# A change to a kernel

A Trainium2 kernel in raw Bass for eight cores. Each change is traced through the code before it is run; then its result is given, and at the end why.

## The inputs

The reference program's inputs, by name, type and shape, before any split over the cores:

~~~text
L0_attn_hidden_states: float32 [4, 2048, 2048]
L0_attn_Wq: float32 [2048, 2048]
L0_attn_bq: float32 [2048]
L0_attn_Wk: float32 [512, 2048]
L0_attn_bk: float32 [512]
L0_attn_Wv: float32 [512, 2048]
L0_attn_bv: float32 [512]
L0_attn_Wo: float32 [2048, 2048]
L0_ffn_down_w: float32 [2048, 1024]
L0_ffn_down_b: float32 [1024]
L0_ffn_up_w: float32 [1024, 2048]
L0_ffn_up_b: float32 [2048]
L0_ffn_router_w: float32 [2048, 8]
L0_ffn_router_b: float32 [8]
L0_ffn_shared_w1: float32 [1024, 1024]
L0_ffn_shared_b1: float32 [1024]
L0_ffn_shared_w2: float32 [1024, 1024]
L0_ffn_shared_b2: float32 [1024]
L0_ffn_core_w: float32 [2048, 2048]
L0_ffn_core_b: float32 [2048]
L0_ffn_e0_w1: float32 [1024, 1024]
L0_ffn_e0_b1: float32 [1024]
L0_ffn_e0_w2: float32 [1024, 1024]
L0_ffn_e0_b2: float32 [1024]
L0_ffn_e1_w1: float32 [1024, 2048]
L0_ffn_e1_b1: float32 [2048]
L0_ffn_e1_w2: float32 [2048, 1024]
L0_ffn_e1_b2: float32 [1024]
L0_ffn_e2_w1: float32 [1024, 3072]
L0_ffn_e2_b1: float32 [3072]
L0_ffn_e2_w2: float32 [3072, 1024]
L0_ffn_e2_b2: float32 [1024]
L0_ffn_e3_w1: float32 [1024, 4096]
L0_ffn_e3_b1: float32 [4096]
L0_ffn_e3_w2: float32 [4096, 1024]
L0_ffn_e3_b2: float32 [1024]
L0_ffn_e4_w1: float32 [1024, 1024]
L0_ffn_e4_b1: float32 [1024]
L0_ffn_e4_w2: float32 [1024, 1024]
L0_ffn_e4_b2: float32 [1024]
L0_ffn_e5_w1: float32 [1024, 2048]
L0_ffn_e5_b1: float32 [2048]
L0_ffn_e5_w2: float32 [2048, 1024]
L0_ffn_e5_b2: float32 [1024]
L0_ffn_e6_w1: float32 [1024, 3072]
L0_ffn_e6_b1: float32 [3072]
L0_ffn_e6_w2: float32 [3072, 1024]
L0_ffn_e6_b2: float32 [1024]
L0_ffn_e7_w1: float32 [1024, 4096]
L0_ffn_e7_b1: float32 [4096]
L0_ffn_e7_w2: float32 [4096, 1024]
L0_ffn_e7_b2: float32 [1024]
~~~

## The kernel

This version passes the check below.

~~~python
import numpy as np
import ml_dtypes
import concourse.bass as bass
import concourse.mybir as mybir
from concourse.bass_utils import run_bass_kernel_spmd
F32 = mybir.dt.float32
BF16 = mybir.dt.bfloat16
I32 = mybir.dt.int32
AF = mybir.ActivationFunctionType
ALU = mybir.AluOpType
AX = mybir.AxisListType
HID = 2048
T = 1024
L = 1024
NE = 8
HE = [1024, 2048, 3072, 4096, 1024, 2048, 3072, 4096]
NCH = [h // 128 for h in HE]
CH_BASE = np.cumsum([0] + NCH).tolist()
NCH_TOT = sum(NCH)
EPS_ATTN = 1e-6
EPS_LN = 1e-5
CAP = [448, 320, 256, 192, 448, 320, 256, 192]
STRIDE = 1032
GROUPS = [(e, g) for e in range(NE) for g in range(HE[e] // 1024)]
NG = len(GROUPS)
WQ0, WO0, DN0, SW1, CO0 = 2, 6, 10, 12, 13
EX0 = 17
SW2 = EX0 + 2 * NG
UP0 = SW2 + 1
NBLK = UP0 + 2
class Count:
    def __init__(self, handle):
        self.h = handle
        self.v = 0
class Lane:
    def __init__(self, count):
        self.count = count
        self.q = []
        self.seen = {}
    def after(self, *toks):
        for tok in toks:
            if tok is None:
                continue
            c, val = tok
            if self.seen.get(id(c), 0) >= val:
                continue
            self.seen[id(c)] = val
            self.q.append(lambda eng, h=c.h, val=val: eng.wait_ge(h, val))
    def do(self, fn, *toks):
        self.after(*toks)
        self.q.append(fn)
    def step(self, fn, *toks):
        self.after(*toks)
        c = self.count
        c.v += 1
        self.q.append(lambda eng, h=c.h: fn(eng).then_inc(h, 1))
        return (c, c.v)
    def dma(self, c, out, in_, *toks):
        self.after(*toks)
        c.v += 16
        self.q.append(lambda eng, h=c.h: eng.dma_start(out, in_).then_inc(h, 16))
        return (c, c.v)
    def branch(self, count):
        kept = (self.q, self.seen, self.count)
        self.q, self.seen, self.count = [], dict(self.seen), count
        return kept
    def join(self, kept, flag):
        body = self.q
        self.q, self.seen, self.count = kept
        def run_if(eng):
            reg = eng.value_load(flag)
            with eng.If(reg > 0):
                for it in body:
                    it(eng)
        self.q.append(run_if)
    def run(self, eng):
        for it in self.q:
            it(eng)
def build_nc():
    C = CAP
    nc = bass.Bass("TRN2", target_bir_lowering=False,
                   detect_race_conditions=False)
    def din(name, shape, dt=F32):
        return nc.dram_tensor(name, list(shape), dt, kind="ExternalInput")
    wts = din("wts", (NBLK, 4, 128, 2048))
    x4 = din("x4", (4, 4, 128, 2048))
    bq_t = din("bq_t", (128, 16))
    bk_b = din("bk_b", (128, 512))
    bv_b = din("bv_b", (128, 512))
    down_b_t = din("down_b_t", (128, 8))
    up_b_t = din("up_b_t", (128, 16))
    core_b_t = din("core_b_t", (128, 16))
    b1_t = din("b1_t", (128, NCH_TOT + 8))
    b2all = din("b2all", (9, L))
    rw32 = din("rw32", (128, 512))
    rb_b = din("rb_b", (128, 64))
    cst_f = din("cst_f", (128, 488))
    cst_h = din("cst_h", (128, 384), BF16)
    sel_h = din("sel_h", (48, 2048), BF16)
    out = nc.dram_tensor("out", [HID, T], F32, kind="ExternalOutput")
    xg = nc.dram_tensor("xg", [NE * STRIDE, L], BF16, kind="Internal")
    yd = nc.dram_tensor("yd", [NE * STRIDE, L], F32, kind="Internal")
    import contextlib
    stx = contextlib.ExitStack()
    def sb(name, shape, dt):
        return stx.enter_context(nc.sbuf_tensor(name, list(shape), dt))
    def cnt(name):
        return Count(stx.enter_context(nc.semaphore(name)))
    bank = [stx.enter_context(nc.psum_tensor(f"bk{i}", [128, 512], F32))
            for i in range(8)]
    bankh = [b.bitcast(BF16) for b in bank]
    rA = sb("rA", (128, 16384), F32)
    rB = sb("rB", (128, 8192), F32)
    rC = sb("rC", (128, 8192), F32)
    rD = sb("rD", (128, 4096), F32)
    rE = sb("rE", (128, 4096), F32)
    rS = sb("rS", (128, 4096), F32)
    ms = sb("ms", (128, 6144), F32)
    smx = sb("smx", (128, 528), F32)
    def hv(t):
        return t[:].bitcast(BF16)
    slot = {
        "A0": hv(rA)[:, 0:8192], "A1": hv(rA)[:, 8192:16384],
        "A2": hv(rA)[:, 16384:24576], "A3": hv(rA)[:, 24576:32768],
        "B0": hv(rB)[:, 0:8192], "B1": hv(rB)[:, 8192:16384],
        "C0": hv(rC)[:, 0:8192], "C1": hv(rC)[:, 8192:16384],
        "D": hv(rD), "E": hv(rE), "S": hv(rS),
    }
    cin = {k: [cnt(f"c{k}_{q}") for q in range(4)] for k in slot}
    bqs = sb("bqs", (128, 16), F32)
    dbs = sb("dbs", (128, 8), F32)
    ubs = sb("ubs", (128, 16), F32)
    cbs = sb("cbs", (128, 16), F32)
    bsum = sb("bsum", (128, 16), F32)
    b1s = sb("b1s", (128, NCH_TOT + 8), F32)
    rbb = sb("rbb", (128, 64), F32)
    cf = sb("cf", (128, 488), F32)
    ch = sb("ch", (128, 384), BF16)
    epsc = sb("epsc", (128, 1), F32)
    wc = sb("wc", (128, 256), BF16)
    gat = sb("gat", (128, 16), F32)
    slt = sb("slt", (128, 16), I32)
    flg = sb("flg", (128, 1), I32)
    matf = cf[:, 0:128]
    selr = cf[:, 128:136]
    w8c = cf[:, 136:200]
    nct = cf[:, 200:264]
    sbase = cf[:, 264:336]
    capc = cf[:, 336:344]
    wct = cf[:, 344:472]
    idb = ch[:, 0:128]
    trib = ch[:, 128:256]
    oneb = ch[:, 256:384]
    kvaug = hv(smx)[:, 0:520]
    ksel = hv(smx)[:, 520:776]
    rws = smx[:, 0:512]
    def msl(a, n=512):
        return ms[:, a:a + n]
    cPE, cAC, cDV, cPO = cnt("cPE"), cnt("cAC"), cnt("cDV"), cnt("cPO")
    c_ld = cnt("c_ld")
    c_zf = cnt("c_zf")
    c_sel = cnt("c_sel")
    c_rw = cnt("c_rw")
    c_xr = [cnt(f"c_xr{i}") for i in range(4)]
    c_sc = cnt("c_sc")
    c_lx = [cnt(f"c_lx{i}") for i in range(4)]
    c_ys = [cnt(f"c_ys{i}") for i in range(4)]
    c_ga = [cnt(f"c_ga{i}") for i in range(2)]
    c_rr = cnt("c_rr")
    c_out = cnt("c_out")
    pe, ac, dv, po, sp = Lane(cPE), Lane(cAC), Lane(cDV), Lane(cPO), Lane(None)
    def load(name, blk, *free):
        po.after(*free)
        return [po.dma(cin[name][q], slot[name][:, q * 2048:(q + 1) * 2048],
                       wts.ap()[blk, q]) for q in range(4)]
    bfree = [None] * 8
    def mm(o, lt, r, a, z, skip=False):
        return lambda e: e.matmul(o, lt, r, start=a, stop=z,
                                  skip_group_check=skip)
    def tp(o, i, idn):
        return lambda e: e.transpose(o, i, idn)
    def act(o, i, f, bias=None, scale=None):
        kw = {}
        if bias is not None:
            kw["bias"] = bias
        if scale is not None:
            kw["scale"] = scale
        return lambda e: e.activation(o, i, f, **kw)
    def tt(o, a, b, op):
        return lambda e: e.tensor_tensor(o, a, b, op)
    def ts(o, a, s1, s2, o1, o2=None):
        if o2 is None:
            return lambda e: e.tensor_scalar(o, a, s1, None, o1)
        return lambda e: e.tensor_scalar(o, a, s1, s2, o1, o2)
    def stt(o, a, s, b, o1, o2):
        return lambda e: e.scalar_tensor_tensor(o, a, s, b, o1, o2)
    def cp(o, i):
        return lambda e: e.tensor_copy(o, i)
    def mset(o, val):
        return lambda e: e.memset(o, val)
    wk, xb, wv = [], [[], [], [], []], []
    for q in range(4):
        cs = slice(q * 2048, (q + 1) * 2048)
        wk.append(po.dma(cin["D"][q], slot["D"][:, cs], wts.ap()[0, q]))
        xb[2].append(po.dma(cin["A2"][q], slot["A2"][:, cs], x4.ap()[2, q]))
        wv.append(po.dma(cin["E"][q], slot["E"][:, cs], wts.ap()[1, q]))
    for b in (3, 0, 1):
        for q in range(4):
            cs = slice(q * 2048, (q + 1) * 2048)
            xb[b].append(po.dma(cin[f"A{b}"][q], slot[f"A{b}"][:, cs],
                                x4.ap()[b, q]))
    bkb, bvb = msl(0), msl(512)
    for s_, d_ in [(bk_b, bkb), (bv_b, bvb), (bq_t, bqs[:]), (down_b_t, dbs[:]),
                   (up_b_t, ubs[:]), (core_b_t, cbs[:]), (b1_t, b1s[:]),
                   (rb_b, rbb[:]), (cst_f, cf[:]), (cst_h, ch[:])]:
        t_ld = sp.dma(c_ld, d_, s_.ap())
    sel = ms[0:48, 4096:5120].bitcast(BF16)
    t_sel = sp.dma(c_sel, sel, sel_h.ap())
    zy = rC[:, 0:1024]
    zt = hv(rC)[:, 0:1024]
    dv.do(mset(epsc[:, 0:1], EPS_LN))
    t_zm = dv.step(mset(zy, 0.0))
    for e in range(NE):
        for r0 in range(0, C[e], 128):
            t_zf = sp.dma(c_zf, xg.ap()[e * STRIDE + r0:e * STRIDE + r0 + 128, :],
                          zt, t_zm)
    skr = [hv(rB)[:, i * 512:(i + 1) * 512] for i in range(8)]
    vr = [hv(rB)[:, 4096 + i * 520:4096 + (i + 1) * 520] for i in range(8)]
    ones4d = hv(rB)[:, 4096:4096 + 8 * 520].rearrange(
        "p (s g c) -> p s g c", g=4, c=130)[:, :, :, 128:130]
    t_one = dv.step(mset(ones4d, 1.0))
    t1 = [msl(1024), msl(1536)]
    t2 = [msl(2048), msl(2560)]
    t3 = [msl(3072), msl(3584)]
    t_sk = [None] * 16
    t_kv = [None] * 16
    t3_tok = [None, None]
    t2_tok = [None, None]
    def kv_evict(s, kb, vb, tk, tv):
        i = s % 2
        ring_free = t_kv[s - 8] if s >= 8 else None
        dv.after(t_ld)
        a = dv.step(tt(t1[i], bank[kb][:], bkb, ALU.add), tk)
        bfree[kb] = a
        m = dv.step(ts(t2[i], t1[i], 0.0, None, ALU.min), a, t2_tok[i])
        x = ac.step(act(t3[i], t2[i], AF.Exp), m, t3_tok[i])
        t2_tok[i] = x
        vd = vr[s % 8].rearrange("p (g c) -> p g c", c=130)[:, :, 0:128]
        v = dv.step(tt(vd, bank[vb][:].rearrange("p (g c) -> p g c", c=128),
                       bvb.rearrange("p (g c) -> p g c", c=128), ALU.add),
                    tv, ring_free, t_one)
        bfree[vb] = v
        t_sk[s] = dv.step(stt(skr[s % 8], t1[i], 0.0, t3[i], ALU.max, ALU.add),
                          x)
        t3_tok[i] = t_sk[s]
    def kv_state(s):
        pe.after(t_sk[s])
        if s == 0:
            pe.after(bfree[6], bfree[7])
        for g in range(4):
            f = mm(bank[6 + g // 2][:, (g % 2) * 130:(g % 2) * 130 + 129],
                   skr[s % 8][:, g * 128:(g + 1) * 128],
                   vr[s % 8][:, g * 130:g * 130 + 129],
                   s == 0 and g % 2 == 0, s == 15, True)
            if g == 3:
                t_kv[s] = pe.step(f)
            else:
                pe.do(f)
    xs = lambda b, jc, s: slot[f"A{b}"][:, jc * 512 + s * 128:
                                        jc * 512 + s * 128 + 128]
    wkc = lambda jc: slot["D"][:, jc * 512:(jc + 1) * 512]
    wvc = lambda jc: slot["E"][:, jc * 512:(jc + 1) * 512]
    tks, tvs = [None] * 4, [None] * 4
    for q in range(4):
        for wsl, wt, b0, tt_ in ((wkc, wk, 0, tks), (wvc, wv, 4, tvs)):
            pe.after(wt[q], xb[2][q])
            for s in range(4):
                for jc in range(4 * q, 4 * q + 4):
                    f = mm(bank[b0 + s][:], xs(2, jc, s), wsl(jc),
                           jc == 0, jc == 15)
                    if jc == 15:
                        tt_[s] = pe.step(f)
                    else:
                        pe.do(f)
    t_x2done = tvs[3]
    for s in range(4):
        kv_evict(s, s, 4 + s, tks[s], tvs[s])
    kv_next = 0
    t_x3done = None
    for n, b in enumerate((3, 0, 1)):
        pe.after(*xb[b])
        for s4 in range(4):
            s = 4 + 4 * n + s4
            kb = 2 * (s % 3)
            toks = []
            for wsl, bi in ((wkc, kb), (wvc, kb + 1)):
                pe.after(bfree[bi])
                for jc in range(16):
                    f = mm(bank[bi][:], xs(b, jc, s4), wsl(jc), jc == 0, jc == 15)
                    if jc == 15:
                        toks.append(pe.step(f))
                    else:
                        pe.do(f)
            kv_evict(s, kb, kb + 1, toks[0], toks[1])
            while kv_next <= s - 3:
                kv_state(kv_next)
                kv_next += 1
            if s == 7:
                t_x3done = toks[1]
    t_kvw = toks[1]
    sp.after(t_x2done)
    for e in range(NE):
        for r0 in range(C[e], STRIDE, 128):
            m = min(128, STRIDE - r0)
            t_zf = sp.dma(c_zf, yd.ap()[e * STRIDE + r0:e * STRIDE + r0 + m, :],
                          zy[0:m, :])
    QS = ["S", "A2", "A3", "C1"]
    wq = [None] * 4
    wq[0] = load("S", WQ0)
    wq[3] = load("C1", WQ0 + 3)
    wq[1] = load("A2", WQ0 + 1, t_x2done)
    wq[2] = load("A3", WQ0 + 2, t_x3done)
    OS = ["D", "E", "S", "B0"]
    wo = [None] * 4
    wo[0] = load("D", WO0, t_kvw)
    wo[1] = load("E", WO0 + 1, t_kvw)
    sq = lambda th, h: slot[f"B{th}"][:, h * 512:(h + 1) * 512]
    at = lambda th, h: slot[f"C{th}"][:, h * 512:(h + 1) * 512]
    rdn = [ms[0:48, 5120:5376].bitcast(BF16), ms[0:48, 5376:5632].bitcast(BF16)]
    rcp = ms[0:16, 5632:6144]
    bcs = [msl(0), msl(512)]
    dv.do(mset(ms[0:48, 5120:5632], 0.0))
    t_sq = [[None] * 16, [None] * 16]
    t_rd = [None, None]
    t_bcs = [None, None]
    t_ksel = None
    def kv_finish():
        for g in range(4):
            c = dv.step(cp(kvaug[:, g * 130:g * 130 + 129],
                           bank[6 + g // 2][:, (g % 2) * 130:(g % 2) * 130 + 129]),
                        t_kv[15])
        z = dv.step(mset(ksel, 0.0))
        bfree[6] = bfree[7] = c
        dv.after(z, c)
        for h in range(16):
            g = h // 4
            k = dv.step(cp(ksel[:, 17 * h:17 * h + 1],
                           kvaug[:, g * 130 + 128:g * 130 + 129]))
        return k
    def den_mm(th, h):
        pe.after(t_sq[th][h], t_ksel)
        if h == 0:
            pe.after(bfree[6 + th])
        f = mm(bank[6 + th][0:16, :], ksel[:, h * 16:h * 16 + 16], sq(th, h),
               h == 0, h == 15)
        return pe.step(f)
    def rden(th, tok):
        a = dv.step(ts(rcp, bank[6 + th][0:16, :], EPS_ATTN, None, ALU.add), tok)
        bfree[6 + th] = a
        b = dv.step(lambda e: e.reciprocal(rcp, rcp), a)
        c = dv.step(cp(rdn[th][0:16, :], rcp), b)
        t_rd[th] = dv.step(tt(rdn[th][32:48, :], rcp, rdn[th][0:16, :],
                              ALU.subtract), c)
    def attn_head(th, h):
        b = pe.step(mm(bank[5][:], sel[:, h * 128:(h + 1) * 128], rdn[th],
                       True, True), t_rd[th], t_sel, bfree[5])
        n = pe.step(mm(bank[4][:], kvaug[:, (h // 4) * 130:(h // 4) * 130 + 128],
                       sq(th, h), True, True), bfree[4])
        c = ac.step(act(bcs[h % 2], bank[5][:], AF.Copy), b, t_bcs[h % 2])
        bfree[5] = c
        t = dv.step(tt(at(th, h), bank[4][:], bcs[h % 2], ALU.mult), n, c, t_zf,
                    q_last[3])
        bfree[4] = t_bcs[h % 2] = t
        return n, t
    t_at = [[None] * 16, [None] * 16]
    t1_tok = [None, None]
    q_last = [None] * 4
    nq = 0
    for th in range(2):
        for f_ in range(16):
            bi = nq % 3
            i = nq % 2
            blk = f_ // 4
            pe.after(bfree[bi], wq[blk][f_ % 4], *xb[th])
            for jc in range(16):
                f = mm(bank[bi][:],
                       slot[QS[blk]][:, (f_ % 4) * 2048 + jc * 128:
                                     (f_ % 4) * 2048 + jc * 128 + 128],
                       slot[f"A{th}"][:, jc * 512:(jc + 1) * 512],
                       jc == 0, jc == 15)
                if jc == 15:
                    tq = pe.step(f)
                else:
                    pe.do(f)
            if th == 1 and f_ % 4 == 3:
                q_last[blk] = tq
            if th == 0 and f_ == 0:
                while kv_next < 16:
                    kv_state(kv_next)
                    kv_next += 1
                t_ksel = kv_finish()
            r = ac.step(act(t1[i], bank[bi][:], AF.Relu, bias=bqs[:, f_:f_ + 1]),
                        tq, t1_tok[i], t3_tok[i])
            m = dv.step(ts(t2[i], bank[bi][:], bqs[:, f_:f_ + 1], 0.0, ALU.add,
                           ALU.min), r, t2_tok[i])
            bfree[bi] = m
            x = ac.step(act(t3[i], t2[i], AF.Exp), m, t3_tok[i])
            t2_tok[i] = x
            ring_free = t_kv[15]
            t_sq[th][f_] = dv.step(tt(sq(th, f_), t1[i], t3[i], ALU.add), x,
                                   ring_free)
            t1_tok[i] = t3_tok[i] = t_sq[th][f_]
            nq += 1
            if f_ >= 2:
                td = den_mm(th, f_ - 2)
            if th == 1 and f_ >= 1:
                t_at[0][f_ - 1] = attn_head(0, f_ - 1)
        if th == 0:
            pend = [14, 15]
            for h in pend:
                td = den_mm(0, h)
            rden(0, td)
    t_at[0][15] = attn_head(0, 15)
    for h in (14, 15):
        td = den_mm(1, h)
    rden(1, td)
    t_qdone = tq
    wo[2] = load("S", WO0 + 2, q_last[0])
    wo[3] = load("B0", WO0 + 3, t_at[0][15][0], t_kv[15])
    y1 = lambda th, oc: rA[:, th * 8192 + oc * 512:th * 8192 + oc * 512 + 512]
    x2b = lambda th, oc: slot[f"B{1 - th}"][:, oc * 512:(oc + 1) * 512]
    gx2 = lambda th, oc: slot[f"C{th}"][:, oc * 512:(oc + 1) * 512]
    xr = [[rA[:, 12288 + i * 512:12288 + (i + 1) * 512] for i in range(4)],
          [msl(1024 + i * 512) for i in range(4)]]
    S1 = [rA[:, 14336:14848], msl(4096)]
    S2 = [rA[:, 14848:15360], msl(4608)]
    sqt = [msl(3072), msl(3584)]
    mean, rstd = msl(0), msl(512)
    tmp = [msl(5120), msl(5632)]
    t_sqt = [t3_tok[0], t3_tok[1]]
    t_xr = [None] * 4
    t_stat = [None, None]
    t_x2 = [[None] * 16, [None] * 16]
    t_x2b = [[None] * 16, [None] * 16]
    t_gx2 = [[None] * 16, [None] * 16]
    t_tmp = [None, None]
    t_mr = None
    wo_done = [[None] * 4, [None] * 4]
    def ln_stats(s1, s2, toks, after_mean):
        a = pe.step(mm(bank[6][:], matf, s1, True, True), bfree[6], *toks)
        b = pe.step(mm(bank[7][:], matf, s2, True, True), bfree[7])
        c = dv.step(cp(mean, bank[6][:]), a, after_mean)
        d = dv.step(tt(rstd, mean, mean, ALU.mult), c)
        e = dv.step(tt(rstd, bank[7][:], rstd, ALU.subtract), b, d)
        bfree[6], bfree[7] = c, e
        f = ac.step(act(rstd, rstd, AF.Sqrt, bias=epsc[:, 0:1]), e)
        return dv.step(lambda en: en.reciprocal(rstd, rstd), f), b
    def ln1_tile(th, oc):
        i = oc % 2
        a = dv.step(tt(tmp[i], y1(th, oc), mean, ALU.subtract), t_stat[th],
                    t_tmp[i])
        b = dv.step(tt(y1(th, oc), tmp[i], rstd, ALU.mult), a)
        t_tmp[i] = b
        t_x2[th][oc] = b
        t_x2b[th][oc] = ac.step(act(x2b(th, oc), y1(th, oc), AF.Copy), b,
                                wo_done[1][3] if th == 1 else t_at[1][15][0])
        t_gx2[th][oc] = ac.step(act(gx2(th, oc), y1(th, oc), AF.Gelu),
                                wo_done[th][3])
    nw = 0
    ys2 = [None, None]
    for th in range(2):
        for oc in range(16):
            bi = nw % 3
            blk = oc // 4
            i = oc % 2
            rb = oc % 4
            xtok = sp.dma(c_xr[rb], xr[th][rb],
                          x4.ap()[th, oc // 4, :, (oc % 4) * 512:(oc % 4) * 512 + 512],
                          t_xr[rb], q_last[2] if th == 0 else None,
                          t1_tok[0], t1_tok[1], t2_tok[0], t2_tok[1])
            pe.after(bfree[bi], wo[blk][oc % 4])
            for fc in range(16):
                if oc == 0:
                    pe.after(t_at[th][fc][1])
                f = mm(bank[bi][:],
                       slot[OS[blk]][:, (oc % 4) * 2048 + fc * 128:
                                     (oc % 4) * 2048 + fc * 128 + 128],
                       at(th, fc), fc == 0, fc == 15)
                if fc == 15:
                    tw = pe.step(f)
                else:
                    pe.do(f)
            if oc % 4 == 3:
                wo_done[th][blk] = tw
            ty = dv.step(tt(y1(th, oc), bank[bi][:], xr[th][rb], ALU.add), tw, xtok)
            bfree[bi] = t_xr[rb] = ty
            tq2 = ac.step(act(sqt[i], y1(th, oc), AF.Square), ty, t_sqt[i])
            if oc == 0:
                q0 = tq2
            elif oc == 1:
                s1t = dv.step(tt(S1[th], y1(th, 0), y1(th, 1), ALU.add), ty)
                s2t = dv.step(tt(S2[th], sqt[0], sqt[1], ALU.add), q0, tq2)
                t_sqt = [s2t, s2t]
            else:
                s1t = dv.step(tt(S1[th], S1[th], y1(th, oc), ALU.add), ty, s1t)
                s2t = dv.step(tt(S2[th], S2[th], sqt[i], ALU.add), tq2, s2t)
                t_sqt[i] = s2t
            nw += 1
            if th == 0:
                t_at[1][oc] = attn_head(1, oc)
            elif oc == 0:
                t_stat[0], _ = ln_stats(S1[0], S2[0], ys2[0], t_at[1][15][1])
            else:
                ln1_tile(0, oc - 1)
        ys2[th] = (s1t, s2t)
    ln1_tile(0, 15)
    dn = [load("D", DN0, wo_done[1][0]), load("E", DN0 + 1, wo_done[1][1])]
    t_rw = sp.dma(c_rw, rws, rw32.ap(), t_at[1][15][0])
    lgt = [msl(1024), msl(1536)]
    t_lg = [None, None]
    t_lgm = [None] * 8
    def router(th):
        pe.after(bfree[5], t_rw)
        for jc in range(16):
            q = jc % 4
            f = mm(bank[5][32 * q:32 * q + 32, :], rws[:, jc * 32:(jc + 1) * 32],
                   y1(th, jc), jc < 4, jc >= 12)
            pe.after(t_x2[th][jc])
            tr = pe.step(f)
        t_lg[th] = dv.step(cp(lgt[th], bank[5][:]), tr)
        bfree[5] = t_lg[th]
    def logits(th):
        if th == 0:
            pe.after(bfree[4])
        for k in range(4):
            ti = 4 * th + k
            t_lgm[ti] = pe.step(mm(bank[4][:, ti * 8:(ti + 1) * 8],
                                   lgt[th][:, k * 128:(k + 1) * 128], selr,
                                   ti == 0, ti == 7, True), t_lg[th])
    gT = lambda th, lc: slot["S"][:, th * 4096 + lc * 512:
                                  th * 4096 + (lc + 1) * 512]
    t_gT = [[None] * 8, [None] * 8]
    dn_last = [None, None]
    nd = 0
    def down_tile(th, lc):
        nonlocal nd
        bi = nd % 3
        blk = lc // 4
        pe.after(bfree[bi], dn[blk][lc % 4])
        for jc in range(16):
            pe.after(t_x2b[th][jc])
            f = mm(bank[bi][:],
                   slot["DE"[blk]][:, (lc % 4) * 2048 + jc * 128:
                                   (lc % 4) * 2048 + jc * 128 + 128],
                   x2b(th, jc), jc == 0, jc == 15)
            if jc == 15:
                td = pe.step(f)
            else:
                pe.do(f)
        dn_last[blk] = td
        t_gT[th][lc] = ac.step(act(gT(th, lc), bank[bi][:], AF.Gelu,
                                   bias=dbs[:, lc:lc + 1]), td,
                               wo_done[1][2])
        bfree[bi] = t_gT[th][lc]
        nd += 1
        return td
    grow = lambda ti: hv(ms)[:, ti * 1024:(ti + 1) * 1024]
    t_gr = [None] * 8
    def grow_tile(ti):
        th, k = ti // 4, ti % 4
        bi = 6 + ti % 2
        pe.after(bfree[bi])
        for lc in range(8):
            t = pe.step(tp(bankh[bi][:, lc * 128:(lc + 1) * 128],
                           gT(th, lc)[:, k * 128:(k + 1) * 128], idb),
                        t_gT[th][lc])
        t_gr[ti] = dv.step(cp(grow(ti), bankh[bi][:]), t, t_lgm[7],
                           t_tmp[0], t_tmp[1])
        bfree[bi] = t_gr[ti]
    router(0)
    for lc in range(2):
        down_tile(0, lc)
    t_stat[1], _ = ln_stats(S1[1], S2[1], ys2[1], t_tmp[1])
    for oc in range(16):
        ln1_tile(1, oc)
    logits(0)
    for lc in range(2, 8):
        t_d0 = down_tile(0, lc)
    router(1)
    sw1 = load("B1", SW1, t_d0)
    down_tile(1, 4)
    logits(1)
    for lc in (5, 6, 7):
        down_tile(1, lc)
    co = [None] * 4
    co[0] = load("E", CO0, dn_last[1])
    def r3(a):
        return a.rearrange("p (t e) -> p t e", e=8)
    def rt(i):
        return ms[:, 5120 + i * 64:5184 + i * 64]
    def bc(a):
        return a.unsqueeze(2).to_broadcast((128, 8, 8))
    lg, e1, mk1, lg2, mk2, wk_, pr, Mf = [rt(i) for i in range(8)]
    sl = ms[:, 5632:5704]
    m1 = ms[:, 5704:5712]
    m2 = ms[:, 5712:5720]
    mx = ms[:, 5720:5728]
    sm = ms[:, 5728:5736]
    p1 = ms[:, 5736:5744]
    t_e = ms[:, 5744:5752]
    sf = ms[:, 5752:5768]
    ov = ms[:, 5768:5776]
    ovm = ms[:, 5776:5777]
    M9 = ms[:, 5780:5816].bitcast(BF16)
    cM = ms[:, 5816:5852].bitcast(BF16)
    cMf = ms[:, 5860:5932]
    def d1(fn, *toks):
        nonlocal t_r
        t_r = dv.step(fn, t_r, *toks)
        return t_r
    t_r = None
    def red(o, a, op):
        return lambda e: e.tensor_reduce(o, r3(a), AX.X, op)
    def routing():
        nonlocal t_r
        d1(tt(lg, bank[4][:, 0:64], rbb[:], ALU.add), t_lgm[7], t_tmp[0], t_tmp[1])
        bfree[4] = t_r
        d1(tt(lg, lg, nct, ALU.add))
        d1(red(m1, lg, ALU.max))
        d1(tt(r3(e1), r3(lg), bc(m1), ALU.is_ge))
        d1(tt(wk_, e1, w8c, ALU.mult))
        d1(red(mx, wk_, ALU.max))
        d1(tt(r3(mk1), r3(wk_), bc(mx), ALU.is_equal))
        d1(stt(lg2, mk1, -1e30, lg, ALU.mult, ALU.add))
        d1(red(m2, lg2, ALU.max))
        d1(tt(r3(e1), r3(lg2), bc(m2), ALU.is_ge))
        d1(tt(wk_, e1, w8c, ALU.mult))
        d1(red(mx, wk_, ALU.max))
        d1(tt(r3(mk2), r3(wk_), bc(mx), ALU.is_equal))
        d1(tt(r3(pr), r3(lg), bc(m1), ALU.subtract))
        x = ac.step(act(pr, pr, AF.Exp), t_r)
        a = dv.step(tt(t_e, m2, m1, ALU.subtract))
        x2 = ac.step(act(t_e, t_e, AF.Exp), a)
        d1(tt(Mf, mk1, mk2, ALU.add))
        d1(mset(cMf, 0.0))
        for t in range(1, 9):
            d1(tt(cMf[:, t * 8:t * 8 + 8], cMf[:, t * 8 - 8:t * 8],
                  Mf[:, t * 8 - 8:t * 8], ALU.add))
        d1(cp(cM, cMf))
        d1(mset(M9, 0.0))
        tm = d1(cp(M9[:, 0:64], Mf))
        pe.do(mm(bank[3][:, 0:72], oneb, cM, True, False), tm, bfree[3])
        tr = pe.step(mm(bank[3][:, 0:72], trib, M9, False, True))
        d1(red(sm, pr, ALU.add), x)
        d1(lambda e: e.reciprocal(sm, sm))
        d1(tt(p1, t_e, sm, ALU.mult), x2)
        d1(tt(p1, p1, sm, ALU.subtract))
        x3 = ac.step(act(t_e, p1, AF.Exp), t_r)
        d1(tt(sl, bank[3][:, 0:72], sbase, ALU.add), tr)
        d1(tt(ov, bank[3][:, 64:72], capc, ALU.subtract))
        bfree[3] = t_r
        d1(tt(wk_, mk1, sl[:, 0:64], ALU.mult))
        d1(red(sf[:, 0:8], wk_, ALU.add))
        d1(tt(wk_, mk2, sl[:, 0:64], ALU.mult))
        d1(red(sf[:, 8:16], wk_, ALU.add))
        t_sl = d1(cp(slt[:], sf))
        d1(lambda e: e.tensor_reduce(ovm, ov, AX.X, ALU.max))
        d1(ts(ovm, ovm, 0.0, None, ALU.max))
        t_fl = d1(cp(flg[:], ovm))
        d1(ts(sm, t_e, 1.0, None, ALU.add), x3)
        d1(lambda e: e.reciprocal(sm, sm))
        g0 = gat[:, 0:8]
        g1 = gat[:, 8:16]
        d1(ts(g0, sm, 10.0, None, ALU.mult))
        d1(tt(g1, g0, t_e, ALU.mult))
        d1(tt(r3(e1), r3(mk1), bc(g0), ALU.mult))
        d1(tt(r3(wk_), r3(mk2), bc(g1), ALU.mult))
        d1(tt(e1, e1, wk_, ALU.add))
        wc3 = wc[:].rearrange("p (t k) -> p t k", k=32)
        d1(cp(wc3[:, :, 8:24], wct.rearrange("p (t k) -> p t k", k=16)))
        t_wc = d1(ts(wc3[:, :, 0:8], r3(e1), -1.0, 10.0, ALU.mult, ALU.add))
        return t_sl, t_fl, t_wc
    for ti in range(4):
        grow_tile(ti)
    t_sl, t_fl, t_wc = routing()
    for lc in range(4):
        t_d1 = down_tile(1, lc)
    co[1] = load("D", CO0 + 1, dn_last[0])
    Us = lambda th, hc: slot["B0"][:, th * 4096 + hc * 512:
                                   th * 4096 + (hc + 1) * 512]
    t_Us = [[None] * 8, [None] * 8]
    nsh = 0
    for hc in range(8):
        for th in range(2):
            bi = nsh % 3
            pe.after(bfree[bi], sw1[hc // 2])
            for lc in range(8):
                f = mm(bank[bi][:],
                       slot["B1"][:, (hc // 2) * 2048 + lc * 256 + (hc % 2) * 128:
                                  (hc // 2) * 2048 + lc * 256 + (hc % 2) * 128 + 128],
                       gT(th, lc), lc == 0, lc == 7)
                pe.after(t_gT[th][lc])
                if lc == 7:
                    tz = pe.step(f)
                else:
                    pe.do(f)
            t_Us[th][hc] = ac.step(act(Us(th, hc), bank[bi][:], AF.Gelu,
                                       bias=b1s[:, NCH_TOT + hc:NCH_TOT + hc + 1]),
                                   tz, t_d1)
            bfree[bi] = t_Us[th][hc]
            nsh += 1
        if hc in (1, 3, 5, 7):
            grow_tile(4 + hc // 2)
    t_sh1 = tz
    for ti in range(8):
        for k in range(2):
            po.after(t_gr[ti], t_sl, t_zf)
            c_sc.v += 16
            def scat(e, ti=ti, k=k):
                return e.indirect_dma_start(
                    xg.ap(), bass.IndirectOffsetOnAxis(
                        ap=slt[:, k * 8 + ti:k * 8 + ti + 1], axis=0),
                    grow(ti), None).then_inc(c_sc.h, 16)
            po.do(scat)
    t_sc = (c_sc, c_sc.v)
    CS = ["E", "D", "B1", "E"]
    co[2] = load("B1", CO0 + 2, t_sh1)
    t_yc = [[None] * 16, [None] * 16]
    co_last = [None] * 4
    nco = 0
    for oc in range(16):
        blk = oc // 4
        for th in range(2):
            bi = nco % 3
            pe.after(bfree[bi], co[blk][oc % 4])
            for jc in range(16):
                pe.after(t_gx2[th][jc])
                f = mm(bank[bi][:],
                       slot[CS[blk]][:, (oc % 4) * 2048 + jc * 128:
                                     (oc % 4) * 2048 + jc * 128 + 128],
                       gx2(th, jc), jc == 0, jc == 15)
                if jc == 15:
                    tc = pe.step(f)
                else:
                    pe.do(f)
            t_yc[th][oc] = dv.step(tt(y1(th, oc), y1(th, oc), bank[bi][:],
                                      ALU.add), tc, t_x2b[th][oc], t_gx2[th][oc])
            bfree[bi] = t_yc[th][oc]
            nco += 1
        if oc % 4 == 3:
            co_last[blk] = tc
        if oc == 3:
            co[3] = load("E", CO0 + 3, co_last[0])
    RING = ["B1", "E", "C0", "C1"]
    ring_free = [co_last[2], co_last[3], co_last[3], co_last[3]]
    order = [(0, 0)]
    for g in range(1, NG):
        order += [(g, 0), (g - 1, 1)]
    order.append((NG - 1, 1))
    wex = {}
    npos = 0
    def next_load(blk):
        nonlocal npos
        s = npos % 4
        npos += 1
        return s, load(RING[s], blk, ring_free[s])
    landing = [hv(ms)[:, 8192 + i * 1024:8192 + (i + 1) * 1024] for i in range(4)]
    Yacc = [msl(i * 1024, 1024) for i in range(4)]
    XgT = lambda b, lc, n: slot["S"][:, b * 4096 + lc * 512:b * 4096 + lc * 512 + n]
    Ub = lambda b, hc, a, n: slot["D"][:, b * 4096 + hc * 512 + a:
                                       b * 4096 + hc * 512 + a + n]
    def tiles(e):
        return [(r0, min(128, C[e] - r0)) for r0 in range(0, C[e], 128)]
    nland = 0
    t_land = [t_r, t_r, t_r, t_r]
    land_of = {}
    def xg_load(e):
        nonlocal nland
        for r0, m in tiles(e):
            i = nland % 4
            nland += 1
            tok = sp.dma(c_lx[i], landing[i][0:m, :],
                         xg.ap()[e * STRIDE + r0:e * STRIDE + r0 + m, :],
                         t_sc, t_land[i])
            land_of[(e, r0)] = (i, tok)
            t_land[i] = None
            xg_tr_plan.setdefault(e, []).append((r0, m, i, tok))
    xg_tr_plan = {}
    xgt_free = [t_sh1, t_sh1]
    t_xgt = {}
    ntr = 0
    def xg_transpose(e, last_gr):
        nonlocal ntr
        b = e % 2
        toks = []
        for r0, m, i, tok in xg_tr_plan[e]:
            bi = 6 + ntr % 2
            ntr += 1
            pe.after(bfree[bi], tok)
            for lc in range(8):
                t = pe.step(tp(bankh[bi][:, lc * 128:lc * 128 + m],
                               landing[i][0:m, lc * 128:(lc + 1) * 128],
                               idb[0:m, 0:m]))
            t_land[i] = t
            dst = slot["S"][:, b * 4096:(b + 1) * 4096].rearrange(
                "p (l n) -> p l n", n=512)[:, :, r0:r0 + m]
            src = bankh[bi].rearrange("p (l n) -> p l n", n=128)[:, :, 0:m]
            c = dv.step(cp(dst, src), t, xgt_free[b], *last_gr)
            bfree[bi] = c
            toks.append(c)
        t_xgt[e] = toks
    u_free = [co_last[1], co_last[1]]
    t_U = {}
    nz = 0
    nm = 0
    def gemm1(gi):
        nonlocal nz
        e, g = GROUPS[gi]
        s, ck = wex[(gi, 0)]
        for hc in range(8):
            bi = nz % 3
            nz += 1
            pe.after(bfree[bi], ck[hc // 2], *t_xgt[e])
            for lc in range(8):
                a = (hc // 2) * 2048 + lc * 256 + (hc % 2) * 128
                f = mm(bank[bi][:, 0:C[e]], slot[RING[s]][:, a:a + 128],
                       XgT(e % 2, lc, C[e]), lc == 0, lc == 7)
                if lc == 7:
                    tz = pe.step(f)
                else:
                    pe.do(f)
            col = CH_BASE[e] + g * 8 + hc
            t_U[(gi, hc)] = ac.step(act(Ub(gi % 2, hc, 0, C[e]),
                                        bank[bi][:, 0:C[e]], AF.Gelu,
                                        bias=b1s[:, col:col + 1]),
                                    tz, u_free[gi % 2])
            bfree[bi] = t_U[(gi, hc)]
        ring_free[s] = tz
        if g == HE[e] // 1024 - 1:
            xgt_free[e % 2] = tz
    t_ydma = [t_sc, t_sc, t_sc, t_sc]
    ytile = {}
    ny = 0
    t_y = {}
    def gemm2(gi):
        nonlocal nm, ny
        e, g = GROUPS[gi]
        last = g == HE[e] // 1024 - 1
        s, ck = wex[(gi, 1)]
        if g == 0:
            for r0, m in tiles(e):
                ytile[(e, r0)] = ny % 4
                ny += 1
        for lh in range(2):
            for r0, m in tiles(e):
                bi = 3 + nm % 3
                nm += 1
                yb = ytile[(e, r0)]
                pe.after(bfree[bi], ck[2 * lh], ck[2 * lh + 1])
                for hc in range(8):
                    a = (2 * lh + hc // 4) * 2048 + (hc % 4) * 512
                    pe.after(t_U[(gi, hc)])
                    f = mm(bank[bi][0:m, :], Ub(gi % 2, hc, r0, m),
                           slot[RING[s]][:, a:a + 512], hc == 0, hc == 7)
                    if hc == 7:
                        tm = pe.step(f)
                    else:
                        pe.do(f)
                dst = Yacc[yb][0:m, lh * 512:(lh + 1) * 512]
                if g == 0:
                    t = dv.step(cp(dst, bank[bi][0:m, :]), tm, t_ydma[yb])
                else:
                    t = dv.step(tt(dst, dst, bank[bi][0:m, :], ALU.add), tm,
                                t_y[(yb, lh)])
                bfree[bi] = t
                t_y[(yb, lh)] = t
        ring_free[s] = tm
        u_free[gi % 2] = tm
        return last
    def y_store(e):
        for r0, m in tiles(e):
            yb = ytile[(e, r0)]
            t_ydma[yb] = sp.dma(c_ys[yb],
                                yd.ap()[e * STRIDE + r0:e * STRIDE + r0 + m, :],
                                Yacc[yb][0:m, :], t_y[(yb, 0)], t_y[(yb, 1)])
    xg_load(0)
    xg_transpose(0, ())
    xg_load(1)
    for idx, (gi, kind) in enumerate(order):
        blk = EX0 + 2 * gi + kind
        wex[(gi, kind)] = next_load(blk)
        e, g = GROUPS[gi]
        ng = HE[e] // 1024
        if kind == 0:
            gemm1(gi)
            if g == ng - 1 and e + 1 < NE:
                xg_transpose(e + 1, ())
                if e + 2 < NE:
                    xg_load(e + 2)
        else:
            if gemm2(gi):
                y_store(e)
    t_lastmm = u_free[(NG - 1) % 2]
    sw2s, sw2 = next_load(SW2)
    up0s, up0 = next_load(UP0)
    up1s, up1 = next_load(UP0 + 1)
    t_yall = list(t_ydma)
    fPE, fAC, fDV = cnt("fPE"), cnt("fAC"), cnt("fDV")
    f_w = [cnt(f"f_w{q}") for q in range(4)]
    f_x = [cnt(f"f_x{i}") for i in range(4)]
    f_y = [cnt(f"f_y{i}") for i in range(4)]
    for ln in (pe, ac, dv, po, sp):
        ln.after(t_fl, t_zf)
    kept = [ln.branch(c) for ln, c in ((pe, fPE), (ac, fAC), (dv, fDV),
                                       (po, None), (sp, None))]
    def beyond():
        fb = list(bfree)
        w_free = t_lastmm
        xt_free = None
        uf = None
        yf = list(t_yall)
        lf = list(t_land)
        nzz = 0
        def fload(blk):
            po.after(w_free)
            return [po.dma(f_w[q], slot["C1"][:, q * 2048:(q + 1) * 2048],
                           wts.ap()[blk, q]) for q in range(4)]
        for e in range(NE):
            for c0 in range(C[e], STRIDE, 512):
                n = min(512, STRIDE - c0)
                tl = [(r, min(128, n - r)) for r in range(0, n, 128)]
                xt = []
                for i, (r, m) in enumerate(tl):
                    row = e * STRIDE + c0 + r
                    tok = sp.dma(f_x[i], landing[i][0:m, :],
                                 xg.ap()[row:row + m, :], lf[i])
                    bi = 6 + i % 2
                    pe.after(fb[bi], tok)
                    for lc in range(8):
                        t = pe.step(tp(bankh[bi][:, lc * 128:lc * 128 + m],
                                       landing[i][0:m, lc * 128:(lc + 1) * 128],
                                       idb[0:m, 0:m]))
                    lf[i] = t
                    dst = slot["S"][:, 0:4096].rearrange(
                        "p (l n) -> p l n", n=512)[:, :, r:r + m]
                    src = bankh[bi].rearrange("p (l n) -> p l n", n=128)[:, :, 0:m]
                    fb[bi] = dv.step(cp(dst, src), t, xt_free, t_lastmm)
                    xt.append(fb[bi])
                ya = {}
                for g in range(HE[e] // 1024):
                    gi = GROUPS.index((e, g))
                    ck = fload(EX0 + 2 * gi)
                    us = []
                    for hc in range(8):
                        bi = nzz % 3
                        nzz += 1
                        pe.after(fb[bi], ck[hc // 2], *xt)
                        for lc in range(8):
                            a = (hc // 2) * 2048 + lc * 256 + (hc % 2) * 128
                            f = mm(bank[bi][:, 0:n], slot["C1"][:, a:a + 128],
                                   XgT(0, lc, n), lc == 0, lc == 7)
                            if lc == 7:
                                w_free = pe.step(f)
                            else:
                                pe.do(f)
                        col = CH_BASE[e] + g * 8 + hc
                        u = ac.step(act(Ub(0, hc, 0, n), bank[bi][:, 0:n], AF.Gelu,
                                        bias=b1s[:, col:col + 1]), w_free, uf,
                                    t_lastmm)
                        fb[bi] = u
                        us.append(u)
                    xt_free = w_free
                    ck = fload(EX0 + 2 * gi + 1)
                    for lh in range(2):
                        for i, (r, m) in enumerate(tl):
                            bi = 3 + nzz % 3
                            nzz += 1
                            pe.after(fb[bi], ck[2 * lh], ck[2 * lh + 1], *us)
                            for hc in range(8):
                                a = (2 * lh + hc // 4) * 2048 + (hc % 4) * 512
                                f = mm(bank[bi][0:m, :], Ub(0, hc, r, m),
                                       slot["C1"][:, a:a + 512], hc == 0, hc == 7)
                                if hc == 7:
                                    w_free = pe.step(f)
                                else:
                                    pe.do(f)
                            dst = Yacc[i][0:m, lh * 512:(lh + 1) * 512]
                            if g == 0:
                                t = dv.step(cp(dst, bank[bi][0:m, :]), w_free, yf[i])
                            else:
                                t = dv.step(tt(dst, dst, bank[bi][0:m, :], ALU.add),
                                            w_free, ya[(i, lh)])
                            fb[bi] = t
                            ya[(i, lh)] = t
                    uf = w_free
                for i, (r, m) in enumerate(tl):
                    row = e * STRIDE + c0 + r
                    yf[i] = sp.dma(f_y[i], yd.ap()[row:row + m, :],
                                   Yacc[i][0:m, :], ya[(i, 0)], ya[(i, 1)])
        for ln in (pe, dv, po, ac):
            ln.after(*yf)
            ln.after(*[t for t in fb if t is not None and t[0] in (fDV, fAC)])
    beyond()
    for ln, k in zip((pe, ac, dv, po, sp), kept):
        ln.join(k, flg[0:1, 0:1])
    Rr = slot["C1"][:, 0:1024]
    coef = slot["C1"][0:17, 1024:2048]
    gb = [[rS[:, i * 2048:i * 2048 + 1024], rS[:, i * 2048 + 1024:i * 2048 + 2048]]
          for i in range(2)]
    t_R1 = po.dma(c_rr, Rr[8:17, :], b2all.ap(), t_lastmm)
    phr = yd.ap().rearrange("(e s) l -> e s l", s=STRIDE)[:, 0, :]
    po.after(*t_yall)
    t_R = po.dma(c_rr, Rr[0:8, :], phr)
    pe.after(t_wc, bfree[7])
    for ti in range(8):
        t = pe.step(tp(bankh[7][0:32, ti * 128:(ti + 1) * 128],
                       wc[:, ti * 32:(ti + 1) * 32], idb))
    t_co = dv.step(cp(coef, bankh[7][0:17, :]), t, t_lastmm)
    bfree[7] = t_co
    accb = [hv(ms)[:, 8192 + i * 1024:8192 + (i + 1) * 1024] for i in range(4)]
    t_acc = [None] * 8
    gb_free = [xgt_free[0], xgt_free[0]]
    accb_free = [t_land[i] for i in range(4)]
    def combine(ti):
        b = ti % 2
        po.after(gb_free[b], xgt_free[1], *t_yall)
        for k in range(2):
            c_ga[b].v += 16
            def gath(e, k=k):
                return e.indirect_dma_start(
                    gb[b][k], None, yd.ap(), bass.IndirectOffsetOnAxis(
                        ap=slt[:, k * 8 + ti:k * 8 + ti + 1], axis=0)
                ).then_inc(c_ga[b].h, 16)
            po.do(gath)
        tg = (c_ga[b], c_ga[b].v)
        a = ac.step(act(gb[b][0], gb[b][0], AF.Copy, scale=gat[:, ti:ti + 1]), tg)
        t_acc[ti] = dv.step(stt(accb[ti % 4], gb[b][1], gat[:, 8 + ti:9 + ti],
                                gb[b][0], ALU.mult, ALU.add), a, tg,
                            accb_free[ti % 4])
        gb_free[b] = t_acc[ti]
    moeT = lambda th, lc: slot["D"][:, th * 4096 + lc * 512:
                                    th * 4096 + (lc + 1) * 512]
    t_mo = [[None] * 8, [None] * 8]
    for ti in range(4):
        combine(ti)
    for th in range(2):
        for lc in range(8):
            pe.after(bfree[lc], sw2[lc // 2])
            for hc in range(8):
                a = (lc // 2) * 2048 + hc * 256 + (lc % 2) * 128
                pe.do(mm(bank[lc][:], slot[RING[sw2s]][:, a:a + 128], Us(th, hc),
                         hc == 0, False), t_Us[th][hc])
        pe.after(t_R, t_R1, t_co)
        for lc in range(8):
            pe.do(mm(bank[lc][:], Rr[0:17, lc * 128:(lc + 1) * 128],
                     coef[:, th * 512:(th + 1) * 512], False, False))
        for k in range(4):
            ti = 4 * th + k
            pe.after(t_acc[ti])
            for lc in range(8):
                f = mm(bank[lc][:, k * 128:(k + 1) * 128],
                       accb[k][:, lc * 128:(lc + 1) * 128], idb, False, k == 3)
                if k < 3 and lc < 7:
                    pe.do(f)
                    continue
                t = pe.step(f)
                if lc == 7:
                    accb_free[k] = t
                if k == 3:
                    if lc % 2 == 0:
                        bfree[lc] = ac.step(act(moeT(th, lc), bank[lc][:], AF.Copy,
                                                scale=0.1), t, t_lastmm)
                    else:
                        bfree[lc] = dv.step(ts(moeT(th, lc), bank[lc][:], 0.1, None,
                                               ALU.mult), t, t_lastmm)
                    t_mo[th][lc] = bfree[lc]
        if th == 0:
            for ti in range(4, 8):
                combine(ti)
    t_sh2 = t
    S1 = [msl(0), msl(512)]
    S2 = [msl(1024), msl(1536)]
    sqt = [msl(2048), msl(2560)]
    mean, rstd = msl(3072), msl(3584)
    tmp4 = [rB[:, i * 512:(i + 1) * 512] for i in range(8)]
    t_bs = dv.step(tt(bsum[:], ubs[:], cbs[:], ALU.add))
    t_sqt = [None, None]
    t_tm = [t_sh2] * 8
    ls = [None, None]
    t_stat = [None, None]
    def ln2_tile(th, oc):
        i = (th * 16 + oc) % 8
        a = po.step(tt(tmp4[i], y1(th, oc), mean, ALU.subtract), t_stat[th], t_tm[i])
        b = dv.step(tt(y1(th, oc), tmp4[i], rstd, ALU.mult), a)
        t_tm[i] = b
        sp.dma(c_out, out.ap()[oc * 128:(oc + 1) * 128, th * 512:(th + 1) * 512],
               y1(th, oc), b)
        return b
    ups = [(up0s, up0), (up1s, up1)]
    nu = 0
    dv.after(*t_yall)
    ac.after(*t_yall)
    po.after(*t_yall)
    for th in range(2):
        for oc in range(16):
            bi = nu % 5
            i = oc % 2
            s, ck = ups[oc // 8]
            pe.after(bfree[bi], ck[(oc % 8) // 2])
            for lc in range(8):
                a = ((oc % 8) // 2) * 2048 + lc * 256 + (oc % 2) * 128
                f = mm(bank[bi][:], slot[RING[s]][:, a:a + 128], moeT(th, lc),
                       lc == 0, lc == 7)
                pe.after(t_mo[th][lc])
                if lc == 7:
                    tu = pe.step(f)
                else:
                    pe.do(f)
            ty = dv.step(stt(y1(th, oc), bank[bi][:], bsum[:, oc:oc + 1],
                             y1(th, oc), ALU.add, ALU.add), tu, t_bs, t_yc[th][oc])
            bfree[bi] = ty
            tq2 = ac.step(act(sqt[i], y1(th, oc), AF.Square), ty, t_sqt[i])
            if oc == 0:
                q0 = tq2
            elif oc == 1:
                s1t = dv.step(tt(S1[th], y1(th, 0), y1(th, 1), ALU.add), ty)
                s2t = po.step(tt(S2[th], sqt[0], sqt[1], ALU.add), q0, tq2)
                t_sqt = [s2t, s2t]
            else:
                s1t = dv.step(tt(S1[th], S1[th], y1(th, oc), ALU.add), ty, s1t)
                s2t = po.step(tt(S2[th], S2[th], sqt[i], ALU.add), tq2, s2t)
                t_sqt[i] = s2t
            nu += 1
            if th == 1:
                if oc == 0:
                    t_stat[0], _ = ln_stats(S1[0], S2[0], ls[0], None)
                else:
                    tl_ = ln2_tile(0, oc - 1)
        ls[th] = (s1t, s2t)
    tl_ = ln2_tile(0, 15)
    t_stat[1], _ = ln_stats(S1[1], S2[1], ls[1], tl_)
    for oc in range(16):
        ln2_tile(1, oc)
    sp.after((c_out, c_out.v))
    with nc.Block("all") as blk:
        @blk.tensor
        def _(e):
            pe.run(e)
        @blk.scalar
        def _(e):
            ac.run(e)
        @blk.vector
        def _(e):
            dv.run(e)
        @blk.gpsimd
        def _(e):
            po.run(e)
        @blk.sync
        def _(e):
            sp.run(e)
    stx.close()
    nc.finalize()
    return nc
def _cols(m, k0, k, c0, n, cc):
    a = m[k0:k0 + k, c0:c0 + n].reshape(k // 128, 128, n // cc, cc)
    return a.transpose(2, 1, 0, 3).reshape(4, 128, 2048)
def _stage_weights(inp):
    f = np.ascontiguousarray
    g = lambda n: inp["L0_ffn_" + n]
    w = np.empty((NBLK, 4, 128, 2048), np.float32)
    for i, n in enumerate(("Wk", "Wv")):
        a = inp["L0_attn_" + n].T.reshape(4, 4, 128, 512)
        w[i] = a.transpose(0, 2, 1, 3).reshape(4, 128, 2048)
    wq, wo = inp["L0_attn_Wq"].T, inp["L0_attn_Wo"].T
    for i in range(4):
        w[WQ0 + i] = _cols(wq, 0, 2048, i * 512, 512, 128)
        w[WO0 + i] = _cols(wo, 0, 2048, i * 512, 512, 128)
        w[CO0 + i] = _cols(g("core_w"), 0, 2048, i * 512, 512, 128)
    for i in range(2):
        w[DN0 + i] = _cols(g("down_w"), 0, 2048, i * 512, 512, 128)
        w[UP0 + i] = _cols(g("up_w"), 0, 1024, i * 1024, 1024, 256)
    w[SW1] = _cols(g("shared_w1"), 0, 1024, 0, 1024, 256)
    w[SW2] = _cols(g("shared_w2"), 0, 1024, 0, 1024, 256)
    for i, (e, gr) in enumerate(GROUPS):
        w[EX0 + 2 * i] = _cols(g(f"e{e}_w1"), 0, 1024, gr * 1024, 1024, 256)
        a = g(f"e{e}_w2")[gr * 1024:(gr + 1) * 1024].reshape(2, 4, 128, 2, 512)
        w[EX0 + 2 * i + 1] = a.transpose(3, 0, 2, 1, 4).reshape(4, 128, 2048)
    m = {"wts": w}
    col = lambda a: f(a.reshape(-1, 128).T)
    m["bq_t"] = col(inp["L0_attn_bq"])
    m["bk_b"] = f(np.broadcast_to(inp["L0_attn_bk"], (128, 512)))
    m["bv_b"] = f(np.broadcast_to(inp["L0_attn_bv"], (128, 512)))
    m["down_b_t"] = col(g("down_b"))
    m["up_b_t"] = col(g("up_b"))
    m["core_b_t"] = col(g("core_b"))
    m["b1_t"] = f(np.concatenate([col(g(f"e{e}_b1")) for e in range(NE)]
                                 + [col(g("shared_b1"))], axis=1))
    m["b2all"] = f(np.stack([g(f"e{e}_b2") for e in range(NE)] + [g("shared_b2")]))
    rw = np.zeros((128, 16, 32), np.float32)
    rw[:, :, 0:8] = g("router_w").reshape(16, 128, 8).transpose(1, 0, 2)
    m["rw32"] = rw.reshape(128, 512)
    m["rb_b"] = f(np.broadcast_to(np.tile(g("router_b"), 8), (128, 64)))
    cost = np.array([2 * 1024 * h for h in HE], np.float32) * np.float32(1e-7)
    cf = np.zeros((128, 488), np.float32)
    cf[:, 0:128] = 1.0 / 2048
    for q in range(4):
        for e in range(8):
            cf[32 * q + e, 128 + e] = 1.0
    cf[:, 136:200] = np.tile(8.0 - np.arange(8), 8)
    cf[:, 200:264] = np.tile(-cost, 8)
    cf[:, 264:336] = np.tile(np.arange(8) * STRIDE + 1.0, 9)
    cf[:, 336:344] = np.array(CAP) - 1.0
    cf[:, 344:472] = np.tile(np.r_[np.full(8, 10.0), 1.0, np.zeros(7)], 8)
    m["cst_f"] = cf
    h = np.zeros((128, 384), np.float32)
    h[:, 0:128] = np.eye(128)
    h[:, 128:256] = np.triu(np.ones((128, 128)), 1)
    h[:, 256:384] = 1.0
    m["cst_h"] = h.astype(ml_dtypes.bfloat16)
    s = np.zeros((48, 16, 128), np.float32)
    for i in range(16):
        s[i, i, :] = 1.0
        s[32 + i, i, :] = 1.0
    m["sel_h"] = s.reshape(48, 2048).astype(ml_dtypes.bfloat16)
    return m
def kernel(**inputs):
    x = np.asarray(inputs["L0_attn_hidden_states"], dtype=np.float32)
    wmap = _stage_weights({k: np.asarray(v, dtype=np.float32)
                           for k, v in inputs.items()
                           if k != "L0_attn_hidden_states"})
    nc = build_nc()
    in_maps = []
    for c in range(8):
        b, half = c // 2, c % 2
        xt = x[b].T.reshape(4, 4, 128, 4, 512).transpose(3, 0, 2, 1, 4)
        if half:
            xt = xt[[2, 3, 0, 1]]
        im = dict(wmap)
        im["x4"] = np.ascontiguousarray(xt).reshape(4, 4, 128, 2048)
        in_maps.append(im)
    res = run_bass_kernel_spmd(nc, in_maps, core_ids=list(range(8)))
    y = np.empty((4, 2048, 2048), dtype=np.float32)
    for c in range(8):
        b, half = c // 2, c % 2
        y[b, half * 1024:(half + 1) * 1024, :] = res.results[c]["out"].T
    return y
~~~

## The check

Each version is built for the chip and then run in the instruction-level simulator with its race detector on. The run must end, and the outputs must be finite and agree with the reference within bounds. A version can fail by a data race, a semaphore race, a deadlock, NaN or inf, wrong values, a read of memory that it has not written, or a refusal by the build. The simulator fills memory that was never written with NaN and refuses most reads of bytes that still belong to an earlier tile. The race detector takes semaphore waits and drains, with what follows from them, as order. Queue order serves between TensorE's matmuls and transposes, except in the row-tile case below; on another engine it does not order a compute instruction's write after an earlier compute instruction's read, whatever the distance. It also counts as data races, when nothing orders them, two engines on one PSUM bank and 32-partition quadrant, reads included; two matmuls from different row tiles of one tiling mode into one bank and quadrant; and two Pool instructions in which different Q7 cores both read or both write the same 16 partitions, the cores being counted from each operand's start partition. A wait on an engine's compute instruction covers its earlier compute instructions. Most reads of SBUF or PSUM bytes last written under another tensor's name are refused, padding included.

## Change 1, to the kernel above

~~~diff
--- before.py
+++ after.py
@@ -19,7 +19,7 @@
 NCH_TOT = sum(NCH)
 EPS_ATTN = 1e-6
 EPS_LN = 1e-5
-CAP = [448, 320, 256, 192, 448, 320, 256, 192]
+CAP = [384, 256, 192, 128, 320, 256, 192, 128]
 STRIDE = 1032
 GROUPS = [(e, g) for e in range(NE) for g in range(HE[e] // 1024)]
 NG = len(GROUPS)
~~~

### Trace

1. The diff has one hunk: `CAP` goes from [448,320,256,192]x2 to [384,256,192,128,320,256,192,128]. It changes `C[e]` in the `xg` and `yd` zero fills, `cf[:, 336:344]` (`capc`), `tiles(e)`, the widths of `XgT`, `Ub` and `bank[bi][:, 0:C[e]]`, and the row ranges in `beyond()`.

2. Do the smaller tiles break the main path's rings? Tile counts become 3,2,2,1,3,2,2,1. Landing slots are e0: 0,1,2; e1: 3,0; e2: 1,2; e3: 3; e4: 0,1,2; e5: 3,0; e6: 1,2; e7: 3. `xg_load(1)` comes after `xg_transpose(0)`, so slot 0 waits on that transpose through `t_land[i]` and slot 3 on `t_r`. Each later `xg_load(e + 2)` follows `xg_transpose(e + 1)`. Every slot holds a transpose token before reuse.

3. `Yacc` takes the same slots by `ny % 4`, at most three per expert. The first copy waits on `t_ydma[yb]`, the store on both `t_y` halves. Shapes: m is 128 or 64, n at most 384, inside a 512-column bank. These places hold.

4. Main-path reads of `xg`: C=384 is zeroed on rows 0..383, 256 on 0..255, 192 on 0..255, 128 on 0..127, 320 on 0..383. Each covers `tiles(e)`, and the scatter waits for `t_zf`. `yd` rows C..1031 are zeroed and rows 0..C-1 stored by `y_store`, so `yd` is fully written.

5. Is the overflow flag raised? `sbase` is e*1032+1, so row 0 is the zero token and an expert fits C-1 tokens. `ov` is the total in `bank[3][:, 64:72]` minus `capc` = C-1. `mk1` and `mk2` each choose one expert per token, so the totals sum to 2*1024 = 2048. Old capacity: 2*1216 - 8 = 2424, so the flag could stay 0. New: 384+256+192+128 = 960, 320+256+192+128 = 896, sum 1856, less 8 is 1848. Since 1848 < 2048, at least one expert exceeds its limit for any router values. `ovm` is at least 1, `flg` is positive, and `eng.If(reg > 0)` is taken on every core.

6. Is the branch sound in synchronization? All five lanes wait on `t_fl, t_zf`. Its loads use C1; positions 40, 41, 42 put SW2, UP0, UP1 in B1, E, C0, so C1 is free. `fload` waits on `w_free`, first `t_lastmm`. `f_x[i]` loads wait on `lf[i]`; `f_y[i]` stores wait on `ya`, whose first copy waited on `yf[i]`. PE, DVE, Pool and ACT end on `yf`. No cycle or missing wait appears; S and D writes wait on `t_lastmm`.

7. What does the branch read? For every expert, not only the overfull one, it loads `xg.ap()[row:row + m, :]` over rows C[e]..1031. For e=3, rows 128..639 then 640..1031 (last piece m=8). Writers of those rows: the zero fill, which stops at 127 for e=3, and the scatter, which reaches only row `count`. Rows beyond C total 8*1032 - 1856 = 6400; the scatter writes at most 2048 rows anywhere, and rounding the zero fills up to 128 adds at most 64 for each of e=2, 4 and 6. Thousands of rows that are read have no writer. `xg` is `kind="Internal"`, so they hold NaN.

8. Does that NaN stay harmless? It lands in `landing[i]`, goes through the PE transpose into S, then into `gemm1`-style matmuls, `Gelu`, `Ub` and `Yacc`, and is stored into `yd`. If the transpose moves elements only, NaN stays in rows that `slt` never names, and the gather avoids them. If it is evaluated as data against the identity, a partly filled tile mixes NaN into good tokens. Either way NaN enters matmuls and activations on the way, with no masking line. Before the change this branch was not forced.

9. Would values otherwise be right? Slots beyond C are recomputed from all groups with the same biases, and stores follow the zero fill, so valid overflow rows would be correct.

10. Weighing: the forced overflow is arithmetic, certain on every schedule, and the branch then reads `xg` rows never written. The failure should show as NaN in the pipeline; a refusal of the unwritten read at the load itself is the alternative. A pass would need NaN to be confined to unused rows and tolerated there. The forecast is NaN.

Verdict before the run: it produces NaN or inf (chance of passing: 14 in 100).

### Result

The version produced NaN or inf.

~~~text
NonfiniteError: xg has 131072 nan elements, 100%
~~~

## Trying a fix

Step 7 found this fault. The 131072 NaN elements of `xg` are 128 rows of 1024, one full tile load in `beyond()`; 100% means no row of it was written. The zero fill must cover every row up to `STRIDE` before the scatter; later zeroing would erase tokens.

~~~diff
--- before.py
+++ after.py
@@ -222,7 +222,8 @@
     t_zm = dv.step(mset(zy, 0.0))
     for e in range(NE):
-        for r0 in range(0, C[e], 128):
-            t_zf = sp.dma(c_zf, xg.ap()[e * STRIDE + r0:e * STRIDE + r0 + 128, :],
-                          zt, t_zm)
+        for r0 in range(0, STRIDE, 128):
+            m = min(128, STRIDE - r0)
+            t_zf = sp.dma(c_zf, xg.ap()[e * STRIDE + r0:e * STRIDE + r0 + m, :],
+                          zt[0:m, :], t_zm)
     skr = [hv(rB)[:, i * 512:(i + 1) * 512] for i in range(8)]
     vr = [hv(rB)[:, 4096 + i * 520:4096 + (i + 1) * 520] for i in range(8)]
~~~

Nine fills per expert now write all 1032 rows, and the scatter already waits for the final `t_zf`, so every branch load finds zeros or tokens. `c_zf` ends at 128 DMAs, a count of 2048. The risk is the branch itself, now forced, with tiles of 8 and 72 rows: its waits on `lf`, `w_free`, `uf` and `yf` appear complete, but a hidden race there remains possible. Chance of passing: 83 in 100.

The patched version passed the check.

The patch cures the fault: each `xg` row now has a writer before the scatter, and all eight smaller capacities stay. The pass also bears out the forced branch with its 8- and 72-row tiles on the checked inputs; the patched version was not run on a chip. It adds no wait beyond the final `t_zf`, already required, and gives up only the narrower fill: more zero writes stand before the scatter.

## Why change 1 failed

The check's rule is that a `dma_start` which reads whole row ranges needs a writer for each row, padding included. The fault comes from the reads in `beyond()`, which take every expert from `C[e]` to 1031 whatever the token count, and which step 5 shows to be certain under the new `CAP`.

The same short fill stood in the passing kernel. There 2424 slots exceeded the 2048 assignments, so the flag could stay 0 and the branch be skipped.

Harm on a chip is unclear. Rows never written are not named by `slt`, but in a partly filled tile they share PE transposes with real tokens, and whether a NaN there would spread is unsettled.

The trace in hindsight. The forecast of NaN was right. Steps 5 and 7 are the deciding steps, and both hold on recounting, as does the figure of 6400 rows beyond `C`. The message names `xg` itself, so the route through transpose, `Gelu` and `Yacc` in step 8 was not needed for the failure. Step 6 found no missing wait in the branch, and the patched version's pass agrees with it; no second fault showed.

To carry over. When a capacity constant shrinks, compare total capacity with total assignments; where an overflow branch can be taken, and not only where it is certain, check that every row it reads, valid or padding, has a writer.
